# A change to a kernel

A Trainium2 kernel in raw Bass. Each change is traced through the code before it is run; then its result is given, and at the end why.

## The inputs

From the reference program:

~~~python
kernel_name = 'mk_xattn_ffn_d2_seqx_r8_4af31b'
~~~

The reference program's inputs, by name, type and shape:

~~~text
x: float32 [32, 128, 128]
ctx_1024: float32 [32, 120, 128]
L0_xattn_in_proj_weight: float32 [384, 128]
L0_xattn_in_proj_bias: float32 [384]
L0_xattn_out_proj_weight: float32 [128, 128]
L0_xattn_out_proj_bias: float32 [128]
L0_xattn_lambda_q1: float32 [4]
L0_xattn_lambda_k1: float32 [4]
L0_xattn_lambda_q2: float32 [4]
L0_xattn_lambda_k2: float32 [4]
L0_ffn_w_qkv: float32 [128, 384]
L0_ffn_w_o: float32 [128, 128]
L0_ffn_g1: float32 [128]
L0_ffn_b1: float32 [128]
L0_ffn_wg: float32 [128, 8]
L0_ffn_w1: float32 [8, 128, 512]
L0_ffn_bb1: float32 [8, 512]
L0_ffn_w2: float32 [8, 512, 128]
L0_ffn_bb2: float32 [8, 128]
L0_ffn_g2: float32 [128]
L0_ffn_b2: float32 [128]
L1_xattn_Wq: float32 [128, 128]
L1_xattn_bq: float32 [128]
L1_xattn_Wk: float32 [128, 128]
L1_xattn_bk: float32 [128]
L1_xattn_Wv: float32 [128, 128]
L1_xattn_bv: float32 [128]
L1_xattn_Wo: float32 [128, 128]
L1_xattn_bo: float32 [128]
L1_ffn_router_w: float32 [4, 128, 4]
L1_ffn_router_b: float32 [4, 4]
L1_ffn_ln_g: float32 [4, 4, 128]
L1_ffn_ln_b: float32 [4, 4, 128]
L1_ffn_w1: float32 [4, 4, 128, 512]
L1_ffn_b1: float32 [4, 4, 512]
L1_ffn_w2: float32 [4, 4, 512, 128]
L1_ffn_b2: float32 [4, 4, 128]
~~~

## The kernel

This version passes the check below. Parts that the changes do not touch are left out, as marked.

~~~python
from contextlib import ExitStack
import concourse.bass as bass
from concourse import mybir
F32 = mybir.dt.float32
BF16 = mybir.dt.bfloat16
ALU = mybir.AluOpType
ACT = mybir.ActivationFunctionType
AX = mybir.AxisListType
P = 128
HEADS = 16
HD = P // HEADS
QUAD = 32
BANK = 512
EPS = 1e-5
LAMBDA_INIT = 0.2
# ... lines 16 to 18 left out
def after(eng, sem, value):
    if not isinstance(value, int) or value > 0:
        eng.wait_ge(sem, value)
# ... lines 22 to 31 left out
class Chain:
    def __init__(self, eng, sem):
        self.eng, self.sem, self.base, self.n = eng, sem, 0, 0
    def slot(self, base):
        self.base, self.n = base, 0
    def link(self, ins):
        self.n += 1
        ins.then_inc(self.sem, 1)
        self.eng.wait_ge(self.sem, self.base + self.n)
# ... lines 41 to 43 left out
        def _(sp):
            for s in sems:
                sp.sem_clear(s)
class Env:
    pass
def attention(nc, env, tag, NB, S, NS, causal, diff, norm, d):
# ... lines 50 to 56 stand in the diff
    VW = QUAD
    kv = P if not causal else 0
    WS = S + P if not causal else P
    use = d["use"]
    with ExitStack() as ctx:
        def sb(name, shape, dt=F32):
            return ctx.enter_context(nc.sbuf_tensor(f"{tag}_{name}", shape, dt))
        def ps(name, shape):
            return ctx.enter_context(nc.psum_tensor(f"{tag}_{name}", shape, F32))
# ... lines 66 to 69 left out
        wT = sb("wT", [P, 4, P])
        qkb = sb("qkb", [P, 2])
        qbs = sb("qbs", [P, 1])
        rows = sb("rows", [1, 3, P])
        mask = sb("mask", [P, 4])
# ... lines 75 to 86 left out
        Va = sb("Va", [P, 2, HEADS, VW])
        Kr = sb("Kr", [P, 2, NX, S], BF16)
        Qr = sb("Qr", [P, NX, P], BF16)
        Km = sb("Km", [P, NX, 4, S], BF16)
        Qm = sb("Qm", [P, NX, 4, P], BF16)
        M = sb("M", [P, NS])
        Mr = sb("Mr", [P, NS])
        nM = sb("nM", [P, G, QUAD], BF16)
        E = sb("E", [P, 4, 4 * P])
        OTs = sb("OTs", [P, NS * QUAD])
        rec = sb("rec", [P, NS])
        pv = sb("pv", [P, NS, HD])
        att = sb("att", [P, P])
        attT = sb("attT", [P, P])
        if causal:
# ... lines 102 to 104 left out
        if norm:
# ... lines 106 to 109 left out
        if diff:
            lq = sb("lq", [P, 4, P // NS])
            lp = sb("lp", [P, 2, P // NS])
            ld = sb("ld", [P, 2])
            le = sb("le", [P, 2])
            nlam = sb("nlam", [P, 1])
        psA = ps("psA", [P, 2, BANK])
# ... lines 117 to 123 stand in the diff
        ctx_in = [sem("ctx_in0"), sem("ctx_in1")]
        setup_done = sem("setup_done")
        lam_dots = sem("lam_dots")
        lam_exp = sem("lam_exp")
        stats_ready = sem("stats_ready")
        rstd_ready = sem("rstd_ready")
# ... lines 130 to 134 left out
        qk_ready = sem("qk_ready")
        parts_ready = sem("parts_ready")
        v_projected = sem("v_projected")
        v_ready = sem("v_ready")
        rows_full = sem("rows_full")
        rows_ready = sem("rows_ready")
        km_ready = sem("km_ready")
        a_full = sem("a_full")
        a_free = sem("a_free")
        nm_ready = sem("nm_ready")
        m_transposed = sem("m_transposed")
        m_rows_ready = sem("m_rows_ready")
        qm_ready = sem("qm_ready")
        b_full = sem("b_full")
        e_ready = sem("e_ready")
        pv_done = sem("pv_done")
        ot_ready = sem("ot_ready")
        back_done = sem("back_done")
        att_ready = sem("att_ready")
        att_transposed = sem("att_transposed")
        attT_ready = sem("attT_ready")
        y_ready = sem("y_ready")
        x_done = sem("x_done")
        stats2_ready = sem("stats2_ready")
        rstd2_ready = sem("rstd2_ready")
        dve_chain = sem("dve_chain")
# ... lines 161 to 172 stand in the diff
        def _(sp):
            if diff:
                sp.dma_start(X[:, 0:4, :], d["x"][0:4].rearrange("b t c -> t b c")).then_inc(x_first, 16)
            sp.dma_start(wT[:, :, :], d["w"]).then_inc(w_in, 16)
            sp.dma_start(qkb[:, :], d["qkb"]).then_inc(w_in, 16)
            sp.dma_start(rows[:, :, :], d["rows"]).then_inc(w_in, 16)
            sp.dma_start(mask[:, :], d["mask"]).then_inc(w_in, 16)
            sp.dma_start(sel[:, :, :], d["sel"]).then_inc(w_in, 16)
            if causal:
                sp.dma_start(cm[:, :, :, :], d["cm"]).then_inc(w_in, 16)
                sp.dma_start(gb[:, :, :], d["gb"].partition_broadcast(P)).then_inc(w_in, 16)
            if diff:
                for n in range(4):
                    sp.dma_start(lq[:, n, :], d["lam"][n].partition_broadcast(P)).then_inc(w_in, 16)
                sp.dma_start(X[:, 4:NB, :], d["x"][4:NB].rearrange("b t c -> t b c")).then_inc(x_rest, 16)
            def slot(i, u):
                n = 2 * i + u
                after(sp, src_transposed, n - 1)
                sp.dma_start(cx[0:S, u, :], d["ctx"][n]).then_inc(ctx_in[u], 16)
# ... lines 192 to 194 left out
        def _(pool):
            chain = Chain(pool, pool_chain)
            HEAD, TAIL = 3, 1 if norm else 0
            def head_rstd(n, u):
                pool.wait_ge(stats_ready, n + 1)
                chain.link(nc.gpsimd.tensor_tensor(veps[:, :], mv[:, u, 1:2], env.eps[:, :], ALU.add))
                nc.gpsimd.tensor_tensor(rstd[:, u:u + 1], veps[:, :], env.minus_half[:, :],
                                        ALU.pow).then_inc(rstd_ready, 1)
            def keep(n, u):
                pool.wait_ge(xn_ready, n + 1)
                nc.gpsimd.tensor_tensor(H[:, n, :], xn[:, u, :], env.zero[:, 0:1].to_broadcast([P, P]),
                                        ALU.add).then_inc(xn_kept, 1)
            def split(n, u):
                pool.wait_ge(qk_ready, n + 1)
                chain.link(nc.gpsimd.tensor_tensor(parts[:, u, 0, :], QK[:, :], env.zero[:, 0:1].to_broadcast([P, S + P]),
                                                  ALU.add))
                chain.link(nc.gpsimd.tensor_tensor(rest[:, :], QK[:, :], parts[:, u, 0, :], ALU.subtract))
                nc.gpsimd.tensor_tensor(parts[:, u, 1, :], rest[:, :], env.zero[:, 0:1].to_broadcast([P, S + P]),
                                        ALU.add).then_inc(parts_ready, 1)
                pool.wait_ge(parts_ready, 2 * n + 1)
                nc.gpsimd.tensor_tensor(parts[:, u, 2, :], rest[:, :], parts[:, u, 1, :],
                                        ALU.subtract).then_inc(parts_ready, 1)
            def tail_rstd(b):
                pool.wait_ge(stats2_ready, b + 1)
                chain.link(nc.gpsimd.tensor_tensor(veps2[:, :], mv2[:, 1:2], env.eps[:, :], ALU.add))
                nc.gpsimd.tensor_tensor(rstd2[:, :], veps2[:, :], env.minus_half[:, :],
                                        ALU.pow).then_inc(rstd2_ready, 1)
            pool.wait_ge(w_in, 16 * n_w)
            chain.slot(0)
            for n in range(2):
                head_rstd(n, n)
                if causal:
                    keep(n, n)
# ... lines 228 to 245 stand in the diff
                act.wait_ge(src_transposed, n + 1)
                nc.scalar.activation(srcT[:, u, :], psH[:, 0:WS], ACT.Copy).then_inc(srcT_ready, 1)
            def head_qk(n):
                act.wait_ge(qk_projected, n + 1)
                after(act, parts_ready, 2 * n)
                nc.scalar.activation(QK[:, 0:S], psH[:, P:P + S], ACT.Identity, bias=qkb[:, 1:2])
                nc.scalar.activation(QK[:, S:S + P], psH[:, 0:P], ACT.Identity, bias=qbs[:, 0:1],
                                     scale=SCALE).then_inc(qk_ready, 1)
            def head_v(n, u):
                act.wait_ge(v_projected, n + 1)
                nc.scalar.activation(Va[0:S, u, :, 0:HD], psH[0:S, 0:P].rearrange("s (h e) -> s h e", e=HD),
# ... lines 257 to 292 stand in the diff
            act.wait_ge(setup_done, 1)
            for n in range(2):
                head_src(n, n)
                head_qk(n)
# ... lines 297 to 314 stand in the diff
            chain = Chain(dve, dve_chain)
            def head_norm(n, u):
                chain.link(nc.vector.bn_stats(stats[:, :], X[:, n, :]))
                apart(nc, env)
                nc.vector.bn_aggr(mv[:, u, :], stats[:, :]).then_inc(stats_ready, 1)
                dve.wait_ge(rstd_ready, n + 1)
                after(dve, src_transposed, n - 1)
                if causal:
                    after(dve, xn_kept, n - 1)
                nc.vector.tensor_scalar(xn[:, u, :], X[:, n, :], mv[:, u, 0:1], rstd[:, u:u + 1],
                                        ALU.subtract, ALU.mult).then_inc(xn_ready, 1)
            def head_km(n, u, half):
                dve.wait_ge(rows_ready, 4 * n + 2 * half + 2)
                x = 4 * half
                for j in range(4):
                    mm = nc.vector.tensor_scalar(Km[0:KR, x:x + 4, j, :], Kr[0:KR, u, x:x + 4, :],
                                                 mask[0:KR, j:j + 1], None, ALU.mult)
                mm.then_inc(km_ready, 1)
            def head_max(n, g):
                dve.wait_ge(a_full, n * G + g + 1)
# ... lines 335 to 374 stand in the diff
                        return
                    dve.wait_ge(x_done, b + 1)
                    apart(nc, env)
                    chain.link(nc.vector.bn_stats(stats2[:, :], X[:, b, :]))
                    apart(nc, env)
                    nc.vector.bn_aggr(mv2[:, :], stats2[:, :]).then_inc(stats2_ready, 1)
                    dve.wait_ge(rstd2_ready, b + 1)
                    chain.link(nc.vector.tensor_scalar(H[:, b, :], X[:, b, :], mv2[:, 0:1], rstd2[:, 0:1],
                                                       ALU.subtract, ALU.mult))
                    return
                dve.wait_ge(xn_kept, b + 1)
                nc.vector.tensor_tensor(z[:, :], H[:, b, :], y, ALU.add).then_inc(x_done, 1)
                dve.wait_ge(x_done, b + 1)
                chain.link(nc.vector.bn_stats(stats2[:, :], z[:, :]))
# ... lines 389 to 399 left out
            nc.vector.memset(nM[:, :, :], 0.0)
            chain.link(nc.vector.memset(Va[:, :, :, :], 0.0))
            chain.link(nc.vector.memset(Va[:, :, :, HD:HD + 1], 1.0))
            if diff:
                for n in range(2):
                    chain.link(nc.vector.tensor_tensor(lp[:, n, :], lq[:, 2 * n, :], lq[:, 2 * n + 1, :], ALU.mult))
                nc.vector.tensor_reduce(ld[:, :], lp[:, :, :], AX.X, ALU.add).then_inc(lam_dots, 1)
                dve.wait_ge(lam_exp, 1)
                chain.link(nc.vector.tensor_tensor(nlam[:, :], le[:, 1:2], le[:, 0:1], ALU.subtract))
                chain.link(nc.vector.tensor_scalar(nlam[:, :], nlam[:, :], -LAMBDA_INIT, None, ALU.add))
            nc.vector.tensor_scalar(qbs[:, :], qkb[:, 0:1], SCALE, None, ALU.mult).then_inc(setup_done, 1)
            if diff:
                dve.wait_ge(x_first, 16)
            for n in range(2):
                head_norm(n, n)
            head_km(0, 0, 0)
# ... lines 416 to 467 stand in the diff
                    pe.wait_ge(ctx_in[u], 16 * (h + 1))
                    mm = nc.tensor.transpose(psH[:, P:P + S], cx[0:S, u, :], ident[0:S, 0:S])
                mm.then_inc(src_transposed, 1)
            def head_qk(n, u):
                pe.wait_ge(srcT_ready, n + 1)
                nc.tensor.matmul(psH[:, 0:P], wT[:, 0, :], srcT[:, u, 0:P], start=True, stop=True)
# ... lines 474 to 480 stand in the diff
            at = [0]
            place = {}
            for x in range(NX):
                for side in range(2):
                    for part in use[x][side]:
                        place[x, side, part] = at[0]
                        at[0] += 1
            def head_rows(n, u, y):
                pe.wait_ge(parts_ready, 2 * (n + 1))
                after(pe, rows_ready, 4 * n + y)
                for x in (2 * y, 2 * y + 1):
                    for side, lo, w, o in ((0, 0, S, (x % 2) * S), (1, S, P, 2 * S + (x % 2) * P)):
                        mine = use[x][side]
                        for part in mine:
                            mm = nc.tensor.matmul(psX[0:KR, o:o + w], sel[:, place[x, side, part], :],
                                                  parts[:, u, part, lo:lo + w], start=(part == mine[0]),
# ... lines 497 to 503 stand in the diff
                    mm = nc.tensor.matmul(psA[:, g % 2, 0:4 * S], Qr[0:KR, x, :], Km[0:KR, x, :, :],
                                          start=(r == 0), stop=(r == R - 1 and not causal))
# ... lines 506 to 521 stand in the diff
                    mm = nc.tensor.matmul(psB[0:S, g % 2, :], Kr[:, u, x, :], Qm[:, x, :, :],
                                          start=(r == 0), stop=(r == R - 1 and not causal))
                if causal:
                    mm = nc.tensor.matmul(psB[0:S, g % 2, :], identb[:, :], cm[:, 1, :, :], start=False, stop=True)
# ... lines 526 to 554 stand in the diff
                head_source(n, 0, n)
                head_qk(n, n)
            for y in range(4):
                head_rows(0, 0, y)
# ... lines 559 to 600 stand in the diff
    X, H, ident = env.X, env.H, env.ident
    post = L == 1
    NCH = env.NB // CB
    K = L * NCH
    FT = 4
# ... lines 606 to 608 left out
    with ExitStack() as ctx:
        def sb(name, shape, dt=F32):
            return ctx.enter_context(nc.sbuf_tensor(f"{tag}_{name}", shape, dt))
        def ps(name, shape):
            return ctx.enter_context(nc.psum_tensor(f"{tag}_{name}", shape, F32))
# ... lines 614 to 661 left out
        psH = ps("psH", [P, BANK])
# ... lines 663 to 690 left out
        x_done = sem("x_done")
# ... lines 692 to 729 left out
        def _(pool):
            chain = Chain(pool, pool_chain)
            def load_source(n, u):
                after(pool, x_transposed, n - 1)
                if not post:
                    pool.wait_ge(x_done, n + 1)
# ... lines 736 to 742 left out
            def add_residual(c):
                pool.wait_ge(x_done, L * NCH + c + 1)
                nc.gpsimd.tensor_tensor(X[:, CB * c:CB * c + CB, :], X[:, CB * c:CB * c + CB, :],
                                        H[:, CB * c:CB * c + CB, :], ALU.add).then_inc(sum_ready, 1)
# ... lines 747 to 751 left out
            def slot(i, u):
                k = 2 * i + u
                first = isinstance(k, int) and k == 0
                last = isinstance(k, int) and k >= K - 2
                end = isinstance(k, int) and k >= K - 1
# ... lines 757 to 777 left out
        def _(act):
            def head_xT(n, u):
                act.wait_ge(x_transposed, n + 1)
                nc.scalar.activation(xT[:, u, :], psH[:, :], ACT.Copy).then_inc(xT_ready, 1)
# ... lines 782 to 784 left out
            def head_xhT(n, u):
                act.wait_ge(xh_transposed, n + 1)
                nc.scalar.activation(xhT[:, u, :], psH[:, :], ACT.Copy).then_inc(xhT_ready, 1)
# ... lines 788 to 800 left out
            def slot(i, u):
                k = 2 * i + u
                end = isinstance(k, int) and k >= K - 1
                for e in range(E):
                    gelus(k, e)
                    if end:
                        continue
                    if e == AT["x"]:
                        head_xT(k + 1, 1 - u)
                    if e == TANH_AT:
                        head_tanh(k + 1)
                    if e == AT["xh"]:
                        head_xhT(k + 1, 1 - u)
                act.wait_ge(y_full, k + 1)
                nc.scalar.activation(yT[:, :], psY[:, :], ACT.Copy).then_inc(yT_ready, 1)
            pairs(act, slot, K)
        @block.vector
        def _(dve):
# ... lines 819 to 823 left out
            def head_norm(n, c):
                if post:
                    return
                for j in range(CB):
                    mm = nc.vector.bn_stats(st[:, j, :], H[:, CB * c + j, :])
                chain.link(mm)
                apart(nc, env)
                for j in range(CB):
                    mm = nc.vector.bn_aggr(mv[:, j, :], st[:, j, :])
                mm.then_inc(stats_ready, 1)
                dve.wait_ge(rstd_ready, n + 1)
                after(dve, xh_transposed, n)
                for j in range(CB):
                    mm = nc.vector.tensor_scalar(xh[:, j, :], H[:, CB * c + j, :], mv[:, j, 0:1],
                                                 rstd[:, j:j + 1], ALU.subtract, ALU.mult)
                mm.then_inc(xh_ready, 1)
            def route_pick(n):
# ... lines 841 to 845 left out
                else:
                    nc.vector.tensor_tensor(lg[:, :, :], full, row(rb[:, bass.ds(l * E, E)]),
                                            ALU.add).then_inc(logits_read, 1)
                dve.wait_ge(logits_read, n + 1)
                link = chain.link
# ... lines 851 to 859 left out
                nc.vector.tensor_tensor(gap[:, :], m1[:, :], m2[:, :], ALU.subtract).then_inc(gap_ready, 1)
            def route_weigh(n, u):
# ... lines 862 to 867 left out
                nc.vector.tensor_tensor(comb[:, :, :], k1[:, :, :], k2[:, :, :], ALU.add).then_inc(comb_ready, 1)
            def head_gT(n, u):
                dve.wait_ge(g_transposed, n + 1)
                nc.vector.tensor_copy(gT[:, u, :], psH[0:E, :]).then_inc(gT_ready, 1)
            def expert_input(k, u, e):
# ... lines 873 to 878 left out
                nc.vector.tensor_scalar(xe[:, e % 2, :], xhT[:, u, :], lng[:, bass.ds(l * E + e, 1)],
                                        lnb[:, bass.ds(l * E + e, 1)], ALU.mult, ALU.add).then_inc(xe_ready, 1)
            def gate_hidden(k, e):
                g = k * E + e
                dve.wait_ge(g_full, g + 1)
                for f in range(FT):
                    dve.wait_ge(h1_ready, FT * g + f + 1)
                    nc.vector.tensor_tensor(h1[:, e % 2, f, :], h1[:, e % 2, f, :], psG[:, e % 2, :],
                                            ALU.mult).then_inc(hg_ready, 1)
            def finish(k, u, c):
                dve.wait_ge(z_full, k + 1)
                zz = psY[:, :].rearrange("t (j m) -> t j m", m=P)
                if not post:
# ... lines 892 to 894 left out
                    mm.then_inc(x_done, 1)
                    return
                nc.vector.tensor_tensor(z[:, :, :], H[:, bass.ds(CB * c, CB), :], zz, ALU.add).then_inc(z_read, 1)
# ... lines 898 to 913 left out
                nc.vector.tensor_tensor(X[:, bass.ds(CB * c, CB), :], X[:, bass.ds(CB * c, CB), :], z[:, :, :],
                                        ALU.add).then_inc(x_done, 1)
            dve.wait_ge(c_in, 16 * (n_c - 1))
            chain.slot(0)
            if not post:
                for c in range(NCH):
                    nc.vector.memset(mark[:, c:c + 1], 0.0).then_inc(x_done, 1)
# ... lines 921 to 924 left out
            SETUP = chain.n
            LINKS = [None, None]
            def slot(i, u):
                k = 2 * i + u
                first = isinstance(k, int) and k == 0
                end = isinstance(k, int) and k >= K - 1
# ... lines 931 to 958 left out
        def _(pe):
# ... lines 960 to 1001 left out
            def outputs(k, u, e):
                g = k * E + e
                if e == 0:
                    after(pe, z_read, k) if post else pe.wait_ge(x_done, k + NCH)
# ... lines 1006 to 1014 left out
            def back(k):
                pe.wait_ge(yT_ready, k + 1)
                for j in range(CB):
                    mm = nc.tensor.transpose(psY[:, P * j:P * j + P], yT[:, P * j:P * j + P], ident[:, :])
                mm.then_inc(z_full, 1)
# ... lines 1020 to 1025 left out
            def slot(i, u):
                k = 2 * i + u
                first = isinstance(k, int) and k == 0
                end = isinstance(k, int) and k >= K - 1
# ... lines 1030 to 1051 left out
def build(nc, a, NB, S):
    with ExitStack() as ctx:
        env = Env()
        env.NB = NB
        env.X = ctx.enter_context(nc.sbuf_tensor("X", [P, NB, P], F32))
        env.H = ctx.enter_context(nc.sbuf_tensor("H", [P, NB, P], F32))
        env.ident = ctx.enter_context(nc.sbuf_tensor("ident", [P, P], F32))
        env.identb = ctx.enter_context(nc.sbuf_tensor("identb", [P, P], BF16))
        env.scratch = ctx.enter_context(nc.sbuf_tensor("scratch", [P, 1], F32))
        env.eps = ctx.enter_context(nc.sbuf_tensor("eps", [P, 1], F32))
        env.zero = ctx.enter_context(nc.sbuf_tensor("zero", [P, 1], F32))
        env.minus_half = ctx.enter_context(nc.sbuf_tensor("minus_half", [P, 1], F32))
        const_in = ctx.enter_context(nc.semaphore("const_in"))
        with nc.Block() as block:
            @block.sync
            def _(sp):
                sp.dma_start(env.ident[:, :], a["c_ident"]).then_inc(const_in, 16)
                sp.dma_start(env.identb[:, :], a["c_identb"]).then_inc(const_in, 16)
# ... lines 1070 to 1089 left out
def set_products(ns, x):
    R = 8 // (ns // 4)
# ... lines 1092 to 1095 left out
def constants(NP, S):
# ... lines 1097 to 1101 left out
    for ns in (32, 16):
        w = 4 * (P // ns)
        R = 8 // (ns // 4)
        mask = NP.zeros((P, 4), "float32")
# ... lines 1106 to 1125 left out
def kernel(**inputs):
# ... lines 1127 to 1131 left out
    NB, T, D = i["x"].shape
    S = i["ctx_1024"].shape[1]
# ... lines 1134 to 1136 left out
    one = np.ones(D, "float32")
# ... lines 1138 to 1170 left out
~~~

## The check

Each version is built for the chip and then run in the instruction-level simulator with its race detector on. The run must end, and the outputs must be finite and agree with the reference within bounds. A version can fail by a data race, a semaphore race, a deadlock, NaN or inf, wrong values, a read of memory that it has not written, or a refusal by the build. The simulator fills memory that was never written with NaN and refuses most reads of bytes that still belong to an earlier tile.

## Change 1, to the kernel above

~~~diff
--- before.py
+++ after.py
@@ -50,7 +50,6 @@
     G = NS // 4
     R = 8 // G
     NX = G * R
-    NT = NX // (4 * R)
     SCALE = 1.0 / float(P // NS) ** 0.5
     X, H, ident, identb = env.X, env.H, env.ident, env.identb
     KR = 96
@@ -117,7 +116,7 @@
         psB = ps("psB", [P, 2, BANK])
         psX = ps("psX", [P, BANK])
         psH = ps("psH", [P, BANK])
-        psO = ps("psO", [P, 2 * BANK])
+        psO = ps("psO", [P, 2, BANK])
         w_in = sem("w_in")
         x_first = sem("x_first")
         x_rest = sem("x_rest")
@@ -161,12 +160,17 @@
         pool_chain = sem("pool_chain")
         n_w = 5 + (2 if causal else 0) + (4 if diff else 0)
         if G == 8:
-            BEFORE = [["rows0"], ["source"], ["rows1"], ["qk"], ["rows2", "max0"], ["max1"],
-                      ["rows3", "max2"], ["v", "max3"]]
+            ORDER = """scores0 lastback scores1 lastatt rows0 values0 mB qmB scores2 lastturn
+                lastattT values1 rows1 kmA scores3 lastproj lastout values2 norm source scores4
+                values3 rows2 max0 scores5 otA values4 max1 rows3 kmB scores6 backA attA values5
+                max2 qk scores7 max3 nmA values6 v max4 values7 otB mA max5 qmA max6 max7 nmB"""
         else:
-            BEFORE = [["rows0", "source"], ["rows1"], ["rows2", "qk"], ["rows3", "max0", "v"]]
-        REST = [f"max{g}" for g in range(4 if G == 8 else 1, G)]
-        BACK = len(REST) // 2
+            ORDER = """scores0 lastback rows0 lastatt mB qmB scores1 values0 lastturn lastattT rows1
+                kmA norm source scores2 values1 lastproj lastout rows2 max0 qk scores3 rows3 kmB
+                values2 max1 nmA v values3 otB max2 mA qmA max3 nmB"""
+        ORDER = ORDER.split()
+        HALF = G // 2
+        OB = 2 if G == 8 else 1
         stage = ExitStack()
         block = stage.enter_context(nc.Block())
         @block.sync
@@ -228,18 +232,21 @@
                 split(n, n)
             def slot(i, u):
                 b = 2 * i + u
+                first = isinstance(b, int) and b == 0
                 last = isinstance(b, int) and b >= NB - 2
                 end = isinstance(b, int) and b >= NB - 1
-                chain.slot(HEAD * 2 + b * (HEAD + TAIL) if not end
-                           else HEAD * NB + (NB - 1) * TAIL)
+                chain.slot(HEAD * 2 if first else
+                           (HEAD * NB if end else HEAD * (b + 2)) + TAIL * (b - 1))
+                if norm and not first:
+                    tail_rstd(b - 1)
                 if not last:
                     head_rstd(b + 2, u)
                     if causal:
                         keep(b + 2, u)
                     split(b + 2, u)
-                if norm:
-                    tail_rstd(b)
             pairs(pool, slot, NB)
+            if norm:
+                tail_rstd(NB - 1)
         @block.scalar
         def _(act):
             def head_src(n, u):
@@ -257,36 +264,28 @@
                                      ACT.Copy).then_inc(v_ready, 1)
             def head_rows(n, u, y):
                 act.wait_ge(rows_full, 4 * n + y + 1)
-                if y == 0:
-                    after(act, qm_ready, n)
+                if y % 2 == 0:
+                    after(act, qm_ready, 2 * n - 1 + y // 2)
                 nc.scalar.activation(Kr[0:KR, u, 2 * y:2 * y + 2, :],
                                      psX[0:KR, 0:2 * S].rearrange("r (x s) -> r x s", x=2), ACT.Copy)
                 nc.scalar.activation(Qr[0:KR, 2 * y:2 * y + 2, :],
                                      psX[0:KR, 2 * S:2 * S + 2 * P].rearrange("r (x t) -> r x t", x=2),
                                      ACT.Copy).then_inc(rows_ready, 1)
-            def head_m(n):
-                for k in range(NT):
-                    act.wait_ge(m_transposed, NT * n + k + 1)
-                    nc.scalar.activation(Qr[KR:P, 4 * k * R:4 * (k + 1) * R:R, :],
-                                         psH[KR:P, :].rearrange("r (g t) -> r g t", g=4),
-                                         ACT.Copy).then_inc(m_rows_ready, 1)
+            def head_m(n, half):
+                act.wait_ge(m_transposed, 2 * n + half + 1)
+                nc.scalar.activation(Qr[KR:P, 4 * half:4 * half + 4:R, :],
+                                     psH[KR:P, 0:HALF * P].rearrange("r (g t) -> r g t", g=HALF),
+                                     ACT.Copy).then_inc(m_rows_ready, 1)
             def exps(b, g):
                 n = b * G + g
                 act.wait_ge(b_full, n + 1)
                 after(act, pv_done, n - 3)
                 nc.scalar.activation(E[0:S, g % 4, :], psB[0:S, g % 2, :], ACT.Exp).then_inc(e_ready, 1)
-            def tail_OT(b):
-                act.wait_ge(pv_done, (b + 1) * G)
-                nc.scalar.activation(OTs[:, :], psO[:, 0:NS * QUAD], ACT.Copy).then_inc(ot_ready, 1)
-            def step(name, b, u, last, end):
-                if name == "source" and not last:
-                    head_src(b + 2, u)
-                if name == "qk" and not last:
-                    head_qk(b + 2)
-                if name == "v" and not end:
-                    head_v(b + 1, 1 - u)
-                if name[:4] == "rows" and not end:
-                    head_rows(b + 1, 1 - u, int(name[4:]))
+            def tail_OT(b, u, k):
+                act.wait_ge(pv_done, b * G + (k + 1) * (G // OB))
+                bank = k if OB == 2 else u
+                nc.scalar.activation(OTs[:, BANK * k:BANK * k + BANK], psO[:, bank, :],
+                                     ACT.Copy).then_inc(ot_ready, 1)
             if diff:
                 act.wait_ge(lam_dots, 1)
                 nc.scalar.activation(le[:, :], ld[:, :], ACT.Exp).then_inc(lam_exp, 1)
@@ -297,18 +296,30 @@
             for y in range(4):
                 head_rows(0, 0, y)
             head_v(0, 0)
-            head_m(0)
+            head_m(0, 0)
             def slot(i, u):
                 b = 2 * i + u
                 last = isinstance(b, int) and b >= NB - 2
                 end = isinstance(b, int) and b >= NB - 1
-                for g in range(G):
-                    for name in BEFORE[g]:
-                        step(name, b, u, last, end)
-                    exps(b, g)
-                tail_OT(b)
-                if not end:
-                    head_m(b + 1)
+                for step in ORDER:
+                    if step[:6] == "scores":
+                        exps(b, int(step[6:]))
+                    if step == "mB":
+                        head_m(b, 1)
+                    if step == "otA":
+                        tail_OT(b, u, 0)
+                    if step == "otB":
+                        tail_OT(b, u, OB - 1)
+                    if step == "source" and not last:
+                        head_src(b + 2, u)
+                    if step == "qk" and not last:
+                        head_qk(b + 2)
+                    if step[:4] == "rows" and not end:
+                        head_rows(b + 1, 1 - u, int(step[4:]))
+                    if step == "v" and not end:
+                        head_v(b + 1, 1 - u)
+                    if step == "mA" and not end:
+                        head_m(b + 1, 0)
             pairs(act, slot, NB)
         @block.vector
         def _(dve):
@@ -335,40 +346,48 @@
                 nc.vector.tensor_reduce(M[:, 4 * g:4 * g + 4],
                                         psA[:, g % 2, 0:4 * S].rearrange("t (j s) -> t j s", j=4),
                                         AX.X, ALU.max).then_inc(a_free, 1)
-            def head_nm(n):
-                dve.wait_ge(a_free, (n + 1) * G)
-                m4 = M[:, :].rearrange("t (g j) -> t g j", j=4)
-                r4 = Mr[:, :].rearrange("t (g j) -> t g j", j=4)
-                chain.link(nc.vector.tensor_scalar(nM[:, :, 0:4], m4, -1.0, None, ALU.mult))
-                chain.link(nc.vector.scalar_tensor_tensor(r4, m4, -1.0, nM[:, :, 0:4], ALU.mult, ALU.subtract))
-                chain.link(nc.vector.tensor_copy(nM[:, :, 4:8], r4))
-                nc.vector.tensor_tensor(nM[:, :, 8:12], r4, nM[:, :, 4:8], ALU.subtract).then_inc(nm_ready, 1)
-            def head_qm(n):
-                dve.wait_ge(m_rows_ready, NT * (n + 1))
+            def head_nm(n, half):
+                dve.wait_ge(a_free, n * G + (half + 1) * HALF)
+                mine = slice(half * HALF, half * HALF + HALF)
+                m4 = M[:, :].rearrange("t (g j) -> t g j", j=4)[:, mine, :]
+                r4 = Mr[:, :].rearrange("t (g j) -> t g j", j=4)[:, mine, :]
+                chain.link(nc.vector.tensor_scalar(nM[:, mine, 0:4], m4, -1.0, None, ALU.mult))
+                chain.link(nc.vector.scalar_tensor_tensor(r4, m4, -1.0, nM[:, mine, 0:4], ALU.mult, ALU.subtract))
+                chain.link(nc.vector.tensor_copy(nM[:, mine, 4:8], r4))
+                nc.vector.tensor_tensor(nM[:, mine, 8:12], r4, nM[:, mine, 4:8],
+                                        ALU.subtract).then_inc(nm_ready, 1)
+            def head_qm(n, half):
+                dve.wait_ge(m_rows_ready, 2 * n + half + 1)
+                after(dve, b_full, (n - 1) * G + (half + 1) * HALF)
+                x = 4 * half
                 for j in range(4):
-                    mm = nc.vector.tensor_scalar(Qm[:, :, j, :], Qr[:, :, :], mask[:, j:j + 1], None, ALU.mult)
+                    mm = nc.vector.tensor_scalar(Qm[:, x:x + 4, j, :], Qr[:, x:x + 4, :], mask[:, j:j + 1],
+                                                 None, ALU.mult)
                 mm.then_inc(qm_ready, 1)
-            def tail_att(b):
-                dve.wait_ge(back_done, b + 1)
-                O = psO[:, 0:NS * QUAD].rearrange("t (n e) -> t n e", e=QUAD)
-                chain.link(nc.vector.reciprocal(rec[:, :], O[:, :, HD]))
-                to = pv[:, :, :] if diff else att[:, :].rearrange("t (n e) -> t n e", e=HD)
+            def tail_att(b, u, k):
+                dve.wait_ge(back_done, OB * b + k + 1)
+                N = NS // OB
+                mine = slice(k * N, k * N + N)
+                O = psO[:, k if OB == 2 else u, :].rearrange("t (n e) -> t n e", e=QUAD)
+                chain.link(nc.vector.reciprocal(rec[:, mine], O[:, :, HD]))
+                to = pv[:, mine, :] if diff else att[:, :].rearrange("t (n e) -> t n e", e=HD)
                 ins = nc.vector.tensor_tensor(to, O[:, :, 0:HD],
-                                              rec[:, :].unsqueeze(2).to_broadcast([P, NS, HD]), ALU.mult)
+                                              rec[:, mine].unsqueeze(2).to_broadcast([P, N, HD]), ALU.mult)
                 if diff:
                     chain.link(ins)
-                    two = pv[:, :, :].rearrange("t (q k j) e -> t q k (j e)", q=4, k=2)
-                    ins = nc.vector.scalar_tensor_tensor(att[:, :].rearrange("t (q m) -> t q m", q=4),
-                                                         two[:, :, 1, :], nlam[:, 0:1], two[:, :, 0, :],
-                                                         ALU.mult, ALU.add)
+                    two = pv[:, mine, :].rearrange("t (q k j) e -> t q k (j e)", q=2, k=2)
+                    ins = nc.vector.scalar_tensor_tensor(
+                        att[:, k * (P // 2):(k + 1) * (P // 2)].rearrange("t (q m) -> t q m", q=2),
+                        two[:, :, 1, :], nlam[:, 0:1], two[:, :, 0, :], ALU.mult, ALU.add)
                 ins.then_inc(att_ready, 1)
-            def tail_attT(b):
+            def tail_attT(b, u):
                 dve.wait_ge(att_transposed, b + 1)
-                nc.vector.tensor_scalar(attT[:, :], psO[:, 0:P], (1.0 - LAMBDA_INIT) if diff else 1.0,
+                nc.vector.tensor_scalar(attT[:, :], psO[:, 1 if OB == 2 else u, 0:P],
+                                        (1.0 - LAMBDA_INIT) if diff else 1.0,
                                         None, ALU.mult).then_inc(attT_ready, 1)
-            def tail_out(b):
+            def tail_out(b, u):
                 dve.wait_ge(y_ready, b + 1)
-                y = psO[:, P:2 * P]
+                y = psO[:, 1 if OB == 2 else u, P:2 * P]
                 if not causal:
                     nc.vector.tensor_tensor(X[:, b, :], X[:, b, :], y, ALU.add).then_inc(x_done, 1)
                     if not norm:
@@ -416,52 +435,58 @@
             head_km(0, 0, 1)
             for g in range(G):
                 head_max(0, g)
-            head_nm(0)
-            head_qm(0)
+            head_nm(0, 0)
+            head_qm(0, 0)
+            head_nm(0, 1)
             SETUP = chain.n
-            LINKS = [None]
-            def step(name, b, u, end):
-                if end:
-                    return
-                if name == "rows1":
-                    head_km(b + 1, 1 - u, 0)
-                if name == "rows3":
-                    head_km(b + 1, 1 - u, 1)
-                if name[:3] == "max":
-                    head_max(b + 1, int(name[3:]))
+            LINKS = [None, None]
             def slot(i, u):
                 b = 2 * i + u
+                first = isinstance(b, int) and b == 0
                 last = isinstance(b, int) and b >= NB - 2
                 end = isinstance(b, int) and b >= NB - 1
-                per = LINKS[0] or 0
-                chain.slot(SETUP + b * per if not end else SETUP + (NB - 2) * per + per - 1)
-                if diff and isinstance(b, int) and b == 0:
-                    dve.wait_ge(x_rest, 16)
-                if not last:
-                    head_norm(b + 2, u)
-                for g in range(G):
-                    for name in BEFORE[g]:
-                        step(name, b, u, end)
-                for k, name in enumerate(REST):
-                    if k == BACK + 1:
-                        tail_att(b)
-                    step(name, b, u, end)
-                if BACK + 1 >= len(REST):
-                    tail_att(b)
-                if not end:
-                    head_nm(b + 1)
-                tail_attT(b)
-                tail_out(b)
-                if not end:
-                    head_qm(b + 1)
-                if LINKS[0] is None:
+                if first:
+                    chain.slot(SETUP)
+                    if diff:
+                        dve.wait_ge(x_rest, 16)
+                else:
+                    chain.slot(SETUP + LINKS[0] + (LINKS[1] or 0) * (b - 1) - (1 if end else 0))
+                for step in ORDER:
+                    if step == "qmB":
+                        head_qm(b, 1)
+                    if step == "attA":
+                        tail_att(b, u, 0)
+                    if step == "norm" and not last:
+                        head_norm(b + 2, u)
+                    if step == "lastatt" and not first:
+                        tail_att(b - 1, 1 - u, OB - 1)
+                    if step == "lastattT" and not first:
+                        tail_attT(b - 1, 1 - u)
+                    if step == "lastout" and not first:
+                        tail_out(b - 1, 1 - u)
+                    if end:
+                        continue
+                    if step[:2] == "km":
+                        head_km(b + 1, 1 - u, "AB".index(step[2]))
+                    if step[:3] == "max":
+                        head_max(b + 1, int(step[3:]))
+                    if step[:2] == "nm":
+                        head_nm(b + 1, "AB".index(step[2]))
+                    if step == "qmA":
+                        head_qm(b + 1, 0)
+                if first:
                     LINKS[0] = chain.n
+                elif LINKS[1] is None:
+                    LINKS[1] = chain.n
             pairs(dve, slot, NB)
+            tail_att(NB - 1, 1, OB - 1)
+            tail_attT(NB - 1, 1)
+            tail_out(NB - 1, 1)
         @block.tensor
         def _(pe):
             def head_source(n, h, u):
                 pe.wait_ge(xn_ready, n + 1)
-                after(pe, m_rows_ready, NT * (n - 1))
+                after(pe, m_rows_ready, 2 * (n - 1))
                 after(pe, qk_ready, n)
                 mm = nc.tensor.transpose(psH[:, 0:P], xn[:, u, :], ident[:, :])
                 if not causal:
@@ -474,7 +499,7 @@
                 nc.tensor.matmul(psH[:, P:P + S], wT[:, 1, :], srcT[:, u, kv:kv + S], start=True,
                                  stop=True).then_inc(qk_projected, 1)
             def head_v(n, u, one):
-                pe.wait_ge(qk_ready, n + 2) if one else pe.wait_ge(m_rows_ready, NT * n)
+                pe.wait_ge(qk_ready, n + 2) if one else pe.wait_ge(m_rows_ready, 2 * n)
                 nc.tensor.matmul(psH[0:S, 0:P], srcT[:, u, kv:kv + S], wT[:, 2, :], start=True, stop=False)
                 nc.tensor.matmul(psH[0:S, 0:P], rows[0:1, 2, 0:S], rows[0:1, 0, :], start=False,
                                  stop=True).then_inc(v_projected, 1)
@@ -497,7 +522,7 @@
                                                   stop=(part == mine[-1]))
                 mm.then_inc(rows_full, 1)
             def head_max(n, g):
-                pe.wait_ge(km_ready, 2 * n + g // (G // 2) + 1)
+                pe.wait_ge(km_ready, 2 * n + g // HALF + 1)
                 after(pe, a_free, n * G + g - 1)
                 for r in range(R):
                     x = g * R + r
@@ -506,16 +531,15 @@
                 if causal:
                     mm = nc.tensor.matmul(psA[:, g % 2, :], identb[:, :], cm[:, 0, :, :], start=False, stop=True)
                 mm.then_inc(a_full, 1)
-            def head_m(n, k):
-                pe.wait_ge(nm_ready, n + 1)
-                pe.wait_ge(v_ready, n + 1)
-                after(pe, m_rows_ready, NT * n + k)
-                for g in range(4 * k, 4 * k + 4):
-                    mm = nc.tensor.matmul(psH[KR:P, (g % 4) * P:(g % 4) * P + P], nM[:, g, :], identb[:, :],
+            def head_m(n, half):
+                pe.wait_ge(nm_ready, 2 * n + half + 1)
+                pe.wait_ge(m_rows_ready, 2 * n + 1) if half else pe.wait_ge(v_ready, n + 1)
+                for g in range(HALF):
+                    mm = nc.tensor.matmul(psH[KR:P, g * P:g * P + P], nM[:, HALF * half + g, :], identb[:, :],
                                           start=True, stop=True)
                 mm.then_inc(m_transposed, 1)
             def scores(b, u, g):
-                pe.wait_ge(qm_ready, b + 1)
+                pe.wait_ge(qm_ready, 2 * b + g // HALF + 1)
                 after(pe, e_ready, b * G + g - 1)
                 for r in range(R):
                     x = g * R + r
@@ -526,29 +550,35 @@
                 mm.then_inc(b_full, 1)
             def values(b, u, g):
                 pe.wait_ge(e_ready, b * G + g + 1)
-                if g == 0:
-                    after(pe, x_done, b)
+                if OB == 2 and g == 0:
+                    after(pe, att_ready, 2 * b - 1)
+                if g == (G // 2 if OB == 2 else 0):
+                    after(pe, x_done, b if OB == 2 else b - 1)
                 per = 4 * HEADS // NS
                 w = 4 * P // per
+                bank = g // 4 if OB == 2 else u
                 for k in range(per):
                     h = g * per + k
-                    j, o = h % 4, (h // 4) * w
-                    mm = nc.tensor.matmul(psO[QUAD * j:QUAD * j + QUAD, o:o + w], Va[0:S, u, h, :],
+                    j, o = h % 4, (h // 4) * w % BANK
+                    mm = nc.tensor.matmul(psO[QUAD * j:QUAD * j + QUAD, bank, o:o + w], Va[0:S, u, h, :],
                                           E[0:S, g % 4, k * w:k * w + w], start=True, stop=True)
                 mm.then_inc(pv_done, 1)
-            def back(b):
-                pe.wait_ge(ot_ready, b + 1)
-                for q in range(G):
-                    mm = nc.tensor.transpose(psO[:, P * q:P * q + P], OTs[:, P * q:P * q + P], ident[:, :])
+            def back(b, u, k):
+                pe.wait_ge(ot_ready, OB * b + k + 1)
+                bank = k if OB == 2 else u
+                for q in range(4):
+                    mm = nc.tensor.transpose(psO[:, bank, P * q:P * q + P],
+                                             OTs[:, BANK * k + P * q:BANK * k + P * q + P], ident[:, :])
                 mm.then_inc(back_done, 1)
-            def turn_att(b):
-                pe.wait_ge(att_ready, b + 1)
-                nc.tensor.transpose(psO[:, 0:P], att[:, :], ident[:, :]).then_inc(att_transposed, 1)
-            def project_out(b):
+            def turn_att(b, u):
+                pe.wait_ge(att_ready, OB * (b + 1))
+                nc.tensor.transpose(psO[:, 1 if OB == 2 else u, 0:P], att[:, :],
+                                    ident[:, :]).then_inc(att_transposed, 1)
+            def project_out(b, u):
                 pe.wait_ge(attT_ready, b + 1)
-                nc.tensor.matmul(psO[:, P:2 * P], attT[:, :], wT[:, 3, :], start=True, stop=False)
-                nc.tensor.matmul(psO[:, P:2 * P], rows[0:1, 2, :], rows[0:1, 1, :], start=False,
-                                 stop=True).then_inc(y_ready, 1)
+                y = psO[:, 1 if OB == 2 else u, P:2 * P]
+                nc.tensor.matmul(y, attT[:, :], wT[:, 3, :], start=True, stop=False)
+                nc.tensor.matmul(y, rows[0:1, 2, :], rows[0:1, 1, :], start=False, stop=True).then_inc(y_ready, 1)
             pe.wait_ge(w_in, 16 * n_w)
             pe.wait_ge(setup_done, 1)
             for n in range(2):
@@ -559,42 +589,43 @@
             head_v(0, 0, True)
             for g in range(G):
                 head_max(0, g)
-            for k in range(NT):
-                head_m(0, k)
-            def step(name, b, i, u, last, end):
-                if name == "source" and not last:
-                    head_source(b + 2, i + 1, u)
-                if name == "qk" and not last:
-                    head_qk(b + 2, u)
-                if name == "v" and not end:
-                    head_v(b + 1, 1 - u, not last)
-                if name[:4] == "rows" and not end:
-                    head_rows(b + 1, 1 - u, int(name[4:]))
-                if name[:3] == "max" and not end:
-                    head_max(b + 1, int(name[3:]))
+            head_m(0, 0)
             def slot(i, u):
                 b = 2 * i + u
+                first = isinstance(b, int) and b == 0
                 last = isinstance(b, int) and b >= NB - 2
                 end = isinstance(b, int) and b >= NB - 1
-                for g in range(G):
-                    for name in BEFORE[g]:
-                        step(name, b, i, u, last, end)
-                    scores(b, u, g)
-                    if g >= 2:
-                        values(b, u, g - 2)
-                values(b, u, G - 2)
-                values(b, u, G - 1)
-                for k, name in enumerate(REST):
-                    if k == BACK:
-                        back(b)
-                    step(name, b, i, u, last, end)
-                turn_att(b)
-                if not end:
-                    head_m(b + 1, 0)
-                project_out(b)
-                if not end and NT == 2:
-                    head_m(b + 1, 1)
+                for step in ORDER:
+                    if step[:6] == "scores":
+                        scores(b, u, int(step[6:]))
+                    if step[:6] == "values":
+                        values(b, u, int(step[6:]))
+                    if step == "mB":
+                        head_m(b, 1)
+                    if step == "backA":
+                        back(b, u, 0)
+                    if step == "lastback" and not first:
+                        back(b - 1, 1 - u, OB - 1)
+                    if step == "lastturn" and not first:
+                        turn_att(b - 1, 1 - u)
+                    if step == "lastproj" and not first:
+                        project_out(b - 1, 1 - u)
+                    if step == "source" and not last:
+                        head_source(b + 2, i + 1, u)
+                    if step == "qk" and not last:
+                        head_qk(b + 2, u)
+                    if step[:4] == "rows" and not end:
+                        head_rows(b + 1, 1 - u, int(step[4:]))
+                    if step == "v" and not end:
+                        head_v(b + 1, 1 - u, not last)
+                    if step[:3] == "max" and not end:
+                        head_max(b + 1, int(step[3:]))
+                    if step == "mA" and not end:
+                        head_m(b + 1, 0)
             pairs(pe, slot, NB)
+            back(NB - 1, 1, OB - 1)
+            turn_att(NB - 1, 1)
+            project_out(NB - 1, 1)
         stage.close()
         clear(nc, sems)
 def mixture(nc, env, tag, E, L, d):
~~~

### Trace

1. Hunks in the diff's order.
 - `NT` goes.
 - `psO` becomes `[P, 2, BANK]`, still two banks.
 - `BEFORE`/`REST`/`BACK` become one `ORDER` per G, plus `HALF` and `OB`.
 - Pool: `tail_rstd(b - 1)` opens slot b, last one after `pairs`; new chain bases.
 - ACT: `head_rows` waits on `qm_ready` by half; `head_m`, `tail_OT` split.
 - DVE: `head_nm`, `head_qm`, `tail_att` split; `tail_*` moves to the next slot; `LINKS` has two entries.
 - PE: `head_m`, `back`, `values`, `turn_att`, `project_out` take halves or banks.

2. Shapes. NS=32 gives G=8, R=1, HALF=4, OB=2; NS=16 gives G=4, R=2, HALF=2, OB=1. `Qr[KR:P, 4 * half:4 * half + 4:R, :]` is 4 or 2 slots, equal to HALF. For NS=32, `per`=2, `w`=256, g=5 gives h=10, o=512 % 512 = 0 in bank 1; for NS=16, o=128g in bank u. PSUM totals 2+2+1+1+2 = 8 banks, unchanged.

3. Is `Qr` or `Kr` overwritten early? `after(act, qm_ready, 2 * n - 1 + y // 2)`: n=1, y=0 asks 1, `head_qm(0, 0)`; y=2 asks 2, `head_qm(0, 1)`. Those cover x 0..3 and 4..7, the slots written. For `Kr[u]` at n=2, y=0 asks 3, and `head_qm(1, 0)` itself waited for `b_full` >= HALF, the scores of block 0 that read x 0..3. Closed.

4. `psH` passes through m(b,1), source, qk, v, m(b+1,0). `head_source(b+2)` waits `m_rows_ready` >= 2(b+1), the evacuation of m(b,1). `head_v(b+1)` waits `qk_ready` >= b+3, or `m_rows_ready` >= 2(b+1) when there is no new source. `head_m(n, 1)` waits 2n+1. Each PE write follows the ACT read.

5. `psO`, OB=2: `values(b, u, 0)` waits `att_ready` >= 2b-1, the `tail_att(b-1, 0)` read of bank 0; g=4 waits `x_done` >= b, the last read of bank 1. OB=1: bank u at block b waits `x_done` >= b-1, `tail_out(b-2)`. The Trainium skill's PSUM page says different engines collide per bank and quadrant; these waits keep them apart. `OTs` is rewritten only after `pv_done` of matmuls behind the earlier `back`; the tensor page has matmuls completing in program order.

6. `nM` rewritten at (n, half) follows `head_qm(n-1, half)` on DVE, which waited `m_rows_ready`. `Qm` waits `b_full`. Both hold.

7. Chains. DVE: slot 0 lacks the previous block's tails, so its own count is LINKS[0]; b=1 starts at SETUP+LINKS[0], b=2 adds LINKS[1]. Slot NB-2 lacks the one `bn_stats` link of `head_norm`, hence the -1 at the end. Pool: b=2 has base 3·4+TAIL·1, since slot 1 did one tail. At the end, 3·NB+TAIL·(NB-2). These agree.

8. Deadlock, G=8. Every engine walks the same list, so a wait should point to an earlier token. `exps(b, 4)` needs `values0`, earlier. `scores4` needs `qmB`, earlier. `lastout` needs `lastproj`, earlier. Pool opens with `tail_rstd(b - 1)`, which needs `stats2_ready` from `lastout`; DVE runs `lastout` before `norm`, so the pool reaches `head_rstd(b + 2)` when `norm` wants it. No cycle here.

9. Deadlock, G=4. This list reads `kmA norm source scores2 values1 lastproj lastout`: `norm` comes before `lastout`. Take b=1 with `norm` true.
 - DVE at `norm`: `head_norm(3, 1)` does `bn_stats`, `bn_aggr` (`stats_ready` = 4), then `dve.wait_ge(rstd_ready, n + 1)`, that is 4.
 - Setup gave `rstd_ready` 2, pool slot 0 (no tail, `first`) gave 3. The fourth comes from `head_rstd(3, 1)` in pool slot 1.
 - Pool slot 1 first runs `tail_rstd(0)`: `pool.wait_ge(stats2_ready, 1)`.
 - `stats2_ready` is incremented only in `tail_out(0)`, at DVE's `lastout`, behind the blocked `norm`.
 DVE waits for Pool and Pool for DVE. Both queues are in order, so no schedule escapes. In the old code `tail_rstd(b)` stood last in the pool's slot, after `head_rstd(b + 2)`, and `head_norm` opened DVE's slot; that pairing had no cycle.

10. Does a G=4 call have `norm` true? The call lines are left out, so only the printed branches can tell. `diff` groups heads as `q=4, k=2, j` of 4, which is NS=32, so a non-diff call is the G=4 one. The causal branch of `tail_out` computes `stats2` without testing `norm`, and the only producer of `rstd2_ready` is `tail_rstd`, so a causal call needs `norm` true. The non-causal branch with `norm` writes normalised rows to `H`. The recursive mixture (`not post`) reads `H` from its start and adds it back to X. A plain G=4 block is then likely the causal one, with `norm` true. Only a causal diff call beside a non-normalising plain one would escape the cycle.

11. Other G=4 waits. `qmB` needs `mB`, earlier; `values0` needs `exps(b, 0)`; `lastattT` needs `lastturn`; `nmA` follows `max1`; `max3` needs `a_free` of `max1`. No second cycle.

12. Weighing. Buffers, banks and chain counts close. The one fault is the pool's `tail_rstd` placed ahead of `head_rstd` while the G=4 list puts `norm` ahead of `lastout`. With `norm` true in that call it is certain at b=1, and nothing else fails before it. The forecast is a hang, with doubt only over the unseen call flags.

Verdict before the run: it deadlocks (chance of passing: 17 in 100).

### Result

The version deadlocked.

~~~text
DeadlockException: Deadlock detected!
simulate(): machine quiescent with 15 timeline(s) still parked — deadlock:
  Core 0: DVE waits for PL, PL waits for DVE.
  The program has branches, so an instruction said to be still to come may never run.
  Core 0: DVE is stuck at I-3147 (EventSemaphore, just before kernel.py:335): sa_rstd_ready (Sem152) is 3 and 
~~~

## Trying a fix

Step 9. The cut message shows `sa_rstd_ready` at 3, where `head_norm(3, 1)` needs 4, with DVE and PL waiting for each other. The `G=4` list needs `norm` after `lastout`; `source` must move too, or PE would stop there before `lastproj`. Reordering the pool would break the `G=8` pairing.

~~~diff
--- before.py
+++ after.py
@@ -167,5 +167,5 @@
         else:
             ORDER = """scores0 lastback rows0 lastatt mB qmB scores1 values0 lastturn lastattT rows1
-                kmA norm source scores2 values1 lastproj lastout rows2 max0 qk scores3 rows3 kmB
+                kmA scores2 values1 lastproj lastout norm source rows2 max0 qk scores3 rows3 kmB
                 values2 max1 nmA v values3 otB max2 mA qmA max3 nmB"""
         ORDER = ORDER.split()
~~~

`lastproj` now feeds `lastout`, whose `stats2_ready` lets the pool pass `tail_rstd(b - 1)` and reach `head_rstd(b + 2)` before `norm` needs it; `source` and `qk` still follow in that order. The tokens per slot are the same, so chain bases stay right, and `psH` keeps its sequence of users. The remaining risk is a race or a wrong value that the early hang hid, perhaps in the halved buffers or in left-out lines. Chance of passing: 85 in 100.

The patched version passed the check.

The run confirms that `lastout` ahead of `norm`, with `source` behind it, ends the deadlock; the patched version was not run on a chip. It cures the fault, giving up the G=4 placement of `norm` and `source` ahead of `scores2`, `values1` and `lastproj`. "Reordering the pool would break the `G=8` pairing" holds only for one fixed order, where `norm` is true; a Pool order chosen per G could mend it too.

## Why change 1 failed

The rule comes from the code: two in-order queues must not each wait for an increment that stands behind the other's wait. Here DVE posts its statistics and then waits at once for Pool's answer, so both must take these exchanges in one order. Before the change, DVE opened its slot with `head_norm` and Pool ended its slot with `tail_rstd(b)`, so the two agreed for both values of G.

A chip would hang too (not run): the waits cannot be met, and the Trainium skill's PSUM page calls these engines' queues strict FIFO.

The trace in hindsight. The forecast was right. Step 9 decided it: its counts for `rstd_ready` recount correctly, and the patched version, which changes only the G=4 order, passes. Step 8 holds a false statement: "Every engine walks the same list"; Pool did not, having a fixed slot that opened with `tail_rstd(b - 1)`, as the same step says later. Step 1 is too wide where it says that `tail_*` moves to the next slot: with `OB` at 2, `tail_att(b, u, 0)` stays in slot b, at `attA`. Step 10 rested on left-out call lines and guessed that a plain G=4 call has `norm` true. The results settle that for `sa`: Pool can hold DVE back there only through `tail_rstd`, and the G=8 order shows no such cycle. Whether `sa` is the causal call is likely but not printed.

To carry over. When a change reorders steps on several engines from per-shape lists, check for each list that two engines exchanging semaphores both ways, such as DVE and Pool here, take those exchanges in the same order, or post each increment before any wait that could hold it back. Include any engine that does not walk the list, and follow cycles that pass through a third engine.
